# A change to a kernel

A Trainium2 kernel in raw Bass. Each change is traced through the code before it is run; then its result is given, and at the end why.

## The inputs

From the reference program:

~~~python
kernel_name = 'mk_conv_preact_d4_conv_nhwc768_r4_266d65'
~~~

The reference program's inputs, by name, type and shape:

~~~text
x: float32 [8, 32, 32, 192]
L0_conv_rope: float32 [1024, 32]
L0_conv_qkv_w: float32 [192, 576]
L0_conv_qkv_b: float32 [576]
L0_conv_proj_w: float32 [192, 192]
L0_conv_proj_b: float32 [192]
L1_conv_in_proj_w: float32 [192, 192]
L1_conv_conv_w: float32 [96, 1, 3, 3]
L1_conv_conv_b: float32 [96]
L1_conv_x_proj_w: float32 [4, 44, 96]
L1_conv_dt_projs_w: float32 [4, 96, 12]
L1_conv_dt_projs_b: float32 [4, 96]
L1_conv_A_logs: float32 [384, 16]
L1_conv_Ds: float32 [384]
L1_conv_out_norm_g: float32 [96]
L1_conv_out_norm_b: float32 [96]
L1_conv_out_proj_w: float32 [192, 96]
L2_conv_qkv_w: float32 [576, 192]
L2_conv_qkv_b: float32 [576]
L2_conv_proj_w: float32 [192, 192]
L2_conv_proj_b: float32 [192]
L2_conv_rel_pos_h: float32 [27, 16]
L2_conv_rel_pos_w: float32 [27, 16]
L3_conv_w_qkv: float32 [192, 576]
L3_conv_w_out: float32 [192, 192]
~~~

## The kernel

This version passes the check below. Parts that the changes do not touch are left out, as marked.

~~~python
from contextlib import ExitStack
import numpy as np
import concourse.bass as bass
from concourse import mybir
F32 = mybir.dt.float32
F32R = mybir.dt.float32r
BF16 = mybir.dt.bfloat16
ALU = mybir.AluOpType
ACT = mybir.ActivationFunctionType
AX = mybir.AxisListType
B, H, W, C = 8, 32, 32, 192
N = H * W
NH, HD = 12, 16
CP = 96
NC = C // CP
P = 128
NT = N // P
HF = 512
NHF = N // HF
NBUF = 4
HC = NH // NC
QR = 3 * HD
TWO = (2, 1)
THREE = (3, 2, 1)
BR = sum(THREE) * HD
DR = QR + 2 * W
VC = 32
VW = HD + 1
MR, MB = 2, 3
GROUP = 6
A_LOG_MAX = 84.0
CONSTANTS = 47
KD, NS, R = 4, 16, 12
DB = P // NS
NG = CP // DB
FOLDS = 32 // DB
BANDS = CP // 32
HSS, HCS = 3, 6
WIN = 7
KROWS = 10
PARTS = {"A": 3, "C": 3, "D": 2}
JOB_OUT = {L: 16 * n for L, n in PARTS.items()}
HEAD_IN = {"A": 16 * 2 * len(THREE), "C": 16 * 2 * len(THREE), "D": 16 * 2 * len(TWO)}
MAX_IN = {"A": 16 * MB, "C": 16 * MB, "D": 16 * MR}
OUT_IN = 16 * 2 * NHF
BACK_IN = 16 * HC
ROWS_IN = 16 * 2 * NBUF
BIG = -2.0 ** 100
FR = P // W
def constants():
    c = {}
    c["ident"] = np.eye(P, dtype=np.float32)
    ch = np.arange(CP)
    c["group"] = ((ch[:, None] // GROUP == ch[None, :] // GROUP) / GROUP).astype(np.float32)
    c["mean"] = np.full((CP, CP), 1.0 / CP, np.float32)
    rot = np.zeros((CP, CP), np.float32)
# ... lines 57 to 63 left out
    tok = np.arange(N)
    hot = np.concatenate([np.arange(H)[:, None] == tok[None, :] // W,
                          np.arange(W)[:, None] == tok[None, :] % W]).astype(np.float32)
    c["onehot"] = np.concatenate([hot, hot])
    start = np.clip(np.arange(H) - WIN // 2, 0, H - WIN)
    seen = (np.arange(H)[:, None] >= start[None, :]) & (np.arange(H)[:, None] < start[None, :] + WIN)
    far = np.where(seen, 0.0, BIG).astype(np.float32)
    c["far"] = np.concatenate([far[:, tok // W], far[:, tok % W]]).astype(np.float32)
# ... lines 72 to 83 left out
    lo[(THREE[0] + THREE[1]) * HD:, 1] = -1.0
    c["lorows"] = lo
    return c
LAYERS = ("A", "B", "C", "D")
ATTN = ("A", "C", "D")
BIASED = ("A", "C")
class Space:
    pass
class ImageSignals:
    def __init__(self, sem):
        self.x_in = sem("x_in")
        self.x_done = sem("x_done")
        self.x_out = sem("x_out")
        self.stats = sem("stats")
        self.stat_sums = sem("stat_sums")
        self.sums_used = sem("sums_used")
        self.var = sem("var")
        self.rstd = sem("rstd")
        self.xn = sem("xn")
class HeadSignals:
    def __init__(self, sem):
        self.qk_ps = sem("qk_ps")
        self.top = sem("top")
        self.low = sem("low")
        self.v_ps = sem("v_ps")
        self.v_used = sem("v_used")
        self.mt = sem("mt")
        self.nm = sem("nm")
        self.odd = sem("odd")
        self.os = sem("os")
        self.o_in = [sem(f"o_in{i}") for i in range(2)]
        self.rdn = sem("rdn")
        self.rd_out = sem("rd_out")
        self.rb_in = sem("rb_in")
        self.oc = [sem(f"oc{i}") for i in range(NC)]
        self.proj_ps = sem("proj_ps")
class LayerSignals:
    def __init__(self, sem, L):
        if L == "A":
            self.raw = sem(f"{L}_raw")
            self.rot_ps = sem(f"{L}_rot_ps")
            self.turned = sem(f"{L}_turned")
            self.cosine = sem(f"{L}_cosine")
            self.rotated = sem(f"{L}_rotated")
        if L != "D":
            self.rest = sem(f"{L}_rest")
            self.mid = sem(f"{L}_mid")
        if L == "C":
            self.rq_ps = sem(f"{L}_rq_ps")
            self.rq_hi = sem(f"{L}_rq_hi")
            self.rq = sem(f"{L}_rq")
        self.s_ps = sem(f"{L}_s_ps")
        self.mx_used = sem(f"{L}_mx_used")
        self.nm_in = sem(f"{L}_nm_in")
        self.st_ps = sem(f"{L}_st_ps")
        self.pt = sem(f"{L}_pt")
        self.pt_used = sem(f"{L}_pt_used")
        self.stored = [sem(f"{L}_stored{i}") for i in range(2)]
        self.heads = [sem(f"{L}_heads{i}") for i in range(NBUF)]
class ScanSignals:
    def __init__(self, sem, L):
# ... lines 145 to 181 left out
def allocate(nc, ctx):
    m = Space()
    def sb(stack, name, shape, dt=F32):
        return stack.enter_context(nc.sbuf_tensor(name, shape, dt))
    def ps(name, shape):
        return ctx.enter_context(nc.psum_tensor(name, shape, F32))
    m.ring = ps("ring", [P, SLOTS, N])
    m.s1 = m.ring[:, 0, :].rearrange("p (a n) -> p a n", a=2)
    m.s2 = m.ring[:, 1:SLOTS, :]
    m.px = ps("px", [P, 2, HF])
    m.x = [sb(ctx, f"x{i}", [CP, NC, N]) for i in range(2)]
# ... lines 193 to 207 left out
    for L in ATTN:
        m.w[L] = Space()
        m.w[L].qkv = sb(ctx, f"qkv_w{L}", [CP, NC, 3 * C])
        m.w[L].proj = sb(ctx, f"proj_w{L}", [CP, NC, C])
        if L in BIASED:
            m.w[L].qkb = sb(ctx, f"qk_b{L}", [CP, 4])
# ... lines 214 to 243 left out
    with ExitStack() as attn:
# ... lines 245 to 253 left out
        m.mx = [sb(attn, f"mx{i}", [P, NT]) for i in range(2)]
        m.nm = sb(attn, "nm", [NT, MR, P], F32R)
        m.nb = sb(attn, "nb", [NT, MB, P], BF16)
        m.nr = sb(attn, "nr", [NT, P])
        with ExitStack() as wide:
            m.qb = [sb(wide, f"qb{i}", [BR + MB, N], BF16) for i in range(NBUF)]
# ... lines 260 to 265 left out
                m.rs = sb(rope, "rs", [CP, N])
# ... lines 267 to 288 left out
    m.qkd = nc.dram_tensor("qk_split", (2, 2, 2, C, N), F32, kind="Internal").ap()
    m.qkp = nc.dram_tensor("qk_parts", (2, 2, 3, C, N), BF16, kind="Internal").ap()
    m.xd = {L: nc.dram_tensor(f"x_{L}", (B, NC, CP, N), F32, kind="Internal").ap() for L in LAYERS[:-1]}
    m.far = nc.dram_tensor("far_rounded", (DR - QR, N), F32, kind="Internal").ap()
    m.near = nc.dram_tensor("near_rounded", (DR - QR + MR, N), F32, kind="Internal").ap()
    m.rd = nc.dram_tensor("reciprocals", (NC, NT * HC, P), F32, kind="Internal").ap()
    def sem(name):
        return ctx.enter_context(nc.semaphore(name))
# ... lines 297 to 310 left out
    return m
def turns(L, img):
    return B * LAYERS.index(L) + img
def begin(eng, m, L):
    if L != LAYERS[0]:
        eng.wait_ge(m.i.x_out, 16 * turns(L, 0))
def load_image(sp, m, L, img, src):
    if img >= 1:
        sp.wait_ge(m.i.x_in, 16 * turns(L, img))
    if img >= 2:
        sp.wait_ge(m.i.x_out, 16 * (turns(L, img) - 1))
    sp.dma_start(m.x[img % 2][:], src[img:img + 1].rearrange("a c p n -> p (a c) n")).then_inc(m.i.x_in, 16)
def store_image(sp, m, L, img, dst):
    sp.wait_ge(m.i.x_done, NC * (turns(L, img) + 1))
    sp.dma_start(dst[img:img + 1].rearrange("a c p n -> p (a c) n"), m.x[img % 2][:]).then_inc(m.i.x_out, 16)
def norm_statistics(nc, m, x, c):
    for f in range(NHF):
        nc.vector.bn_stats(m.gn[:, c, f, :], x[:, c, f * HF:(f + 1) * HF])
def norm_moments(nc, m, turn):
    nc.vector.drain()
    for c in range(NC):
        nc.vector.bn_aggr(m.mv[:, c, :], m.gn[:, c, :, :])
    nc.vector.drain()
    nc.vector.tensor_tensor(m.gt[:], m.mv[:, :, 0], m.mv[:, :, 0], ALU.mult)
    nc.vector.drain()
    nc.vector.tensor_tensor(m.mv[:, :, 1], m.mv[:, :, 1], m.gt[:], ALU.add).then_inc(m.i.stats, 1)
def norm_variance(nc, dve, m, sums, turn):
    dve.wait_ge(m.i.stat_sums, turn + 1)
    nc.vector.tensor_copy(m.gs[:], sums.rearrange("p (c s) -> p c s", c=NC)).then_inc(m.i.sums_used, 1)
    nc.vector.drain()
    nc.vector.tensor_tensor(m.gt[:], m.gs[:, :, 0], m.gs[:, :, 0], ALU.mult)
    nc.vector.drain()
    nc.vector.tensor_tensor(m.gv[:], m.gs[:, :, 1], m.gt[:], ALU.subtract).then_inc(m.i.var, 1)
def norm_apply(nc, dve, m, x, turn):
    dve.wait_ge(m.i.rstd, turn + 1)
    for c in range(NC):
        nc.vector.tensor_scalar(m.xn[:, c, :], x[:, c, :], m.gs[:, c, 0:1], m.gr[:, c:c + 1],
                                ALU.subtract, ALU.mult).then_inc(m.i.xn, 1)
def norm_scalar(nc, act, m, turn):
    act.wait_ge(m.i.var, turn + 1)
    nc.scalar.activation(m.gl[:], m.gv[:], ACT.Ln, bias=m.eps[:, 0:1])
    nc.scalar.drain()
    nc.scalar.activation(m.gr[:], m.gl[:], ACT.Exp, scale=-0.5).then_inc(m.i.rstd, 1)
def norm_tensor(nc, pe, m, out, turn):
    pe.wait_ge(m.i.stats, turn + 1)
    nc.tensor.matmul(out, m.group[:], m.mv[:].rearrange("p c s -> p (c s)"),
                     start=True, stop=True).then_inc(m.i.stat_sums, 1)
def flat(ps):
    return ps.rearrange("p a n -> p (a n)")
SLOTS = 3
STEPS = {"A": NT, "C": NT, "D": NT // 2}
LEAD = {"A": 13, "C": 13, "D": 8}
PTB = 4
JOBS = [(0, 0), (1, 0), (0, 1), (1, 1)]
VTILES = 4
AHEAD = {"A": dict(norm=42, jobs=(48, 52, 60, 64), tokens=(54, 57)),
         "C": dict(norm=42, jobs=(48, 52, 58, 62), tokens=(54, 56)),
         "D": dict(norm=27, jobs=(32, 35, 38, 41), tokens=(34, 37))}
JOB_LAGS = {"A": dict(job=0, raw=0, rot=2, turn=2, cosine=2, sum=4, top=5, rest=6, mid=7, low=8, part=9),
            "C": dict(job=0, top=0, rest=0, mid=1, low=2, part=3),
            "D": dict(job=0, top=0, low=0, part=1)}
BEHIND = {"A": dict(reciprocal=21, back=21, spread=22, normal=22, proj=31),
          "C": dict(reciprocal=20, back=20, spread=21, normal=21, proj=29),
          "D": dict(reciprocal=13, back=13, spread=13, normal=13, proj=20)}
def per_image(L):
    return NH * STEPS[L]
def agenda(L):
    plan = {}
    def put(n, kind, img, i=0):
        plan.setdefault(n, []).append((kind, img, i))
    size, lead = per_image(L), LEAD[L]
    ahead, behind = AHEAD[L], BEHIND[L]
    for img in range(B):
        start = size * (img - 1)
        for c in range(NC):
            put(start + ahead["norm"] + c, "statistics", img, c)
        put(start + ahead["norm"] + 1, "moments", img)
        put(start + ahead["norm"] + 3, "sums", img)
        put(start + ahead["norm"] + 4, "apply", img)
        for i, n in enumerate(ahead["jobs"]):
            for kind, lag in JOB_LAGS[L].items():
                put(start + n + lag, kind, img, i)
        for i, n in enumerate(ahead["tokens"]):
            put(start + n, "tokens", img, i)
        for c, end in ((0, size * img + lead + 7 * STEPS[L] - behind["reciprocal"]), (1, size * (img + 1))):
            for kind in ("reciprocal", "back", "spread", "normal"):
                put(end + behind[kind], kind, img, c)
        for c in range(NC):
            put(size * (img + 1) + behind["proj"] + c, "proj", img, c)
        put(size * (img + 1) + behind["proj"] + 2, "leave", img)
    return plan
def turns_of(L, plan):
    return range(min(plan), max(plan) + 1)
def spans(L):
    if L == "D":
        keys = [(W * min(max(FR * t - WIN // 2, 0), H - KROWS), W * KROWS) for t in range(NT)]
        queries = [(P * min(max(t - 1, 0), NT - 3), 3 * P) for t in range(NT)]
    else:
        keys = queries = [(0, N)] * NT
    return keys, queries
def relatives(L, n):
    h, left = divmod(n + 4, STEPS[L])
    return [(h, left)] if L == "C" and 0 <= h < NH * B and left < 2 else []
def maxima_ready(L, n):
    return n % STEPS[L] == 0 and 0 < n <= per_image(L) * B
def ring(L):
    units, plan = [], agenda(L)
    total, lead = per_image(L) * B, LEAD[L]
    for n in turns_of(L, plan):
        for unit in plan.get(n, []):
            if unit[0] in ("sums", "job", "rot", "tokens", "proj"):
                units.append(unit)
        for h, axis in relatives(L, n):
            units.append(("relative", h, axis))
        if 0 <= n < total:
            units.append(("scores", n))
        if maxima_ready(L, n):
            units.append(("maxima", n // STEPS[L] - 1))
        if 0 <= n - lead < total:
            units.append(("weights", n - lead))
    return units
def slots(L):
    return {unit: i % SLOTS for i, unit in enumerate(ring(L))}
def by_image(ap, axis):
    return ap.rearrange("p (c r) -> p r c", r=H) if axis else ap.rearrange("p (r c) -> p r c", r=H)
def attn_tensor(nc, pe, m, L):
    s, a, w = m.s[L], m.a, m.w[L]
    keys, queries = spans(L)
    steps, total, lead = STEPS[L], per_image(L) * B, LEAD[L]
    images, heads = B * ATTN.index(L), NH * B * ATTN.index(L)
    units, plan = ring(L), agenda(L)
    place = {unit: i for i, unit in enumerate(units)}
    begin(pe, m, L)
    def claim(unit):
        i = place[unit]
        if i >= SLOTS:
            old = units[i - SLOTS]
            if old[0] == "scores":
                pe.wait_ge(s.mx_used, old[1] + 1)
            elif old[0] == "weights":
                pe.wait_ge(s.pt, old[1] + 1)
            elif old[0] == "maxima":
                pe.wait_ge(a.nm, heads + old[1] + 1)
            elif old[0] == "relative":
                pe.wait_ge(s.rq, 2 * old[1] + old[2] + 1)
            elif old[0] == "sums":
                pe.wait_ge(m.i.sums_used, turns(L, old[1]) + 1)
            elif old[0] == "tokens":
                pe.wait_ge(a.v_used, 2 * (images + old[1]) + old[2] + 1)
            elif old[0] == "rot":
                pe.wait_ge(s.turned, 4 * old[1] + old[2] + 1)
            elif old[0] == "proj":
                pe.wait_ge(m.i.x_done, NC * turns(L, old[1]) + old[2] + 1)
            elif L == "A":
                pe.wait_ge(s.raw, 4 * old[1] + old[2] + 1)
            elif L == "C":
                pe.wait_ge(s.rest, 4 * old[1] + old[2] + 1)
            else:
                pe.wait_ge(a.low, 4 * (images + old[1]) + old[2] + 1)
        return m.ring[:, i % SLOTS, :]
    def job(img, i):
        which, c = JOBS[i]
        out = claim(("job", img, i))
        if i == 0:
            pe.wait_ge(m.i.xn, NC * (turns(L, img) + 1))
        for f in range(NHF):
            for kc in range(NC):
                last = nc.tensor.matmul(
                    out[0:CP, f * HF:(f + 1) * HF],
                    w.qkv[:, kc, which * C + c * CP:which * C + (c + 1) * CP],
                    m.xn[:, kc, f * HF:(f + 1) * HF], start=kc == 0, stop=kc == NC - 1)
        last.then_inc(a.qk_ps, 1)
    def rotate(img, i):
        out = claim(("rot", img, i))
        pe.wait_ge(s.raw, 4 * img + i + 1)
        for f in range(NHF):
            last = nc.tensor.matmul(out[0:CP, f * HF:(f + 1) * HF], m.rot[:], m.raw[i % 2][:, f * HF:(f + 1) * HF],
                                    start=True, stop=True)
        last.then_inc(s.rot_ps, 1)
    def tokens(img, i):
        out = claim(("tokens", img, i))
        for v in range(VTILES):
            t = VTILES * i + v
            at = v // 2 * HF + v % 2 * C
            for kc in range(NC):
                last = nc.tensor.matmul(out[:, at:at + C], m.xn[:, kc, t * P:(t + 1) * P],
                                        w.qkv[:, kc, 2 * C:3 * C], start=kc == 0, stop=kc == NC - 1)
        last.then_inc(a.v_ps, 1)
    def project(img, c):
        out = claim(("proj", img, c))
        for kc in range(NC):
            if c == 0:
                pe.wait_ge(a.oc[kc], images + img + 1)
            src = m.ocm[:, kc, :] if kc else m.ocn[:]
            for f in range(NHF):
                last = nc.tensor.matmul(out[0:CP, f * HF:(f + 1) * HF], w.proj[:, kc, c * CP:(c + 1) * CP],
                                        src[:, f * HF:(f + 1) * HF], start=kc == 0, stop=kc == NC - 1)
        last.then_inc(a.proj_ps, 1)
    def arrived(h):
        pe.wait_ge(s.heads[h % NBUF], HEAD_IN[L] * (h // NBUF + 1))
    def relative(h, axis):
        out = claim(("relative", h, axis))
        if axis == 0:
            arrived(h)
        table = (m.relh, m.relw)[axis]
        qb = m.qb[h % NBUF]
        for r in range(H):
            q = qb[0:BR, r:N:W] if axis else qb[0:BR, r * W:(r + 1) * W]
            last = nc.tensor.matmul(out[0:H, r * W:(r + 1) * W], table[:, r, :], q, start=True, stop=True)
        last.then_inc(s.rq_ps, 1)
    def scores(n):
        h, i = divmod(n, steps)
        out = claim(("scores", n))
        u = h % NBUF
        if i == 0:
            if L == "C":
                pe.wait_ge(s.rq, 2 * h + 2)
            else:
                arrived(h)
            if h == 0 and L == "D":
                pe.wait_ge(m.rows_in, ROWS_IN)
        for f in range(2):
            if L == "D":
                t = 2 * i + f
                k0, nk = keys[t]
                last = nc.tensor.matmul(out[:, f * HF:f * HF + nk], m.qs[u][0:DR, t * P:(t + 1) * P],
                                        m.ks[u][0:DR, k0:k0 + nk], start=True, stop=True)
            else:
                q, half = slice(i * P, (i + 1) * P), slice(f * HF, (f + 1) * HF)
                last = nc.tensor.matmul(out[:, half], m.qb[u][0:BR, q], m.kb[u][0:BR, half],
                                        start=True, stop=L == "A")
                if L == "C":
                    last = nc.tensor.matmul(out[:, half], m.rq[u][:, q], m.hot[:, half], start=False, stop=True)
        last.then_inc(s.s_ps, 1)
    def maxima(h):
        out = claim(("maxima", h))
        pe.wait_ge(s.mx_used, steps * (h + 1))
        nc.tensor.transpose(out[0:NT, 0:P], m.mx[h % 2][:], m.ident[:]).then_inc(a.mt, 1)
    def weights(g):
        h, i = divmod(g, steps)
        out = claim(("weights", g))
        u = h % NBUF
# ... lines 553 to 562 left out
                last = nc.tensor.matmul(out[:, half], m.kb[u][:, k], m.qb[u][:, half], start=True, stop=L == "A")
# ... lines 564 to 566 left out
    def seen_by(parity, f):
        return [t for t in range(parity, NT, 2) if queries[t][0] < (f + 1) * HF and sum(queries[t]) > f * HF]
    def values(h, i):
        unit = steps * h + (i if L == "D" else 2 * i + 1)
        img, head = divmod(h, NH)
        pe.wait_ge(s.pt, unit + 1)
        if i == 0:
            if heads + h >= 2:
                pe.wait_ge(a.os, heads + h - 1)
            pe.wait_ge(a.v_used, 2 * (images + img + 1))
        for parity in range(2):
# ... lines 578 to 587 left out
        last.then_inc(s.pt_used, 1 if L == "D" else 2)
    for n in turns_of(L, plan):
        for kind, img, i in plan.get(n, []):
            if kind == "sums":
                norm_tensor(nc, pe, m, claim((kind, img, i))[0:CP, 0:2 * NC], turns(L, img))
            if kind == "job":
                job(img, i)
            if kind == "rot":
                rotate(img, i)
            if kind == "tokens":
                tokens(img, i)
            if kind == "proj":
                project(img, i)
        for h, axis in relatives(L, n):
            relative(h, axis)
        if 0 <= n < total:
            scores(n)
        if maxima_ready(L, n):
            maxima(n // steps - 1)
        g = n - lead
        if L != "D" and g % 2 == 1 and 3 <= g <= total + 1:
            values(*divmod(g // 2 - 1, steps // 2))
        if 0 <= g < total:
            weights(g)
        if L == "D" and 1 <= g <= total:
            values(*divmod(g - 1, steps))
def attn_scalar(nc, act, m, L):
    s, a, w = m.s[L], m.a, m.w[L]
    steps, total, lead = STEPS[L], per_image(L) * B, LEAD[L]
    images, heads = B * ATTN.index(L), NH * B * ATTN.index(L)
    slot, plan = slots(L), agenda(L)
    _, queries = spans(L)
    begin(act, m, L)
    def biased(out, img, i):
        which, c = JOBS[i]
        nc_bias = w.qkb[:, 2 * which + c:2 * which + c + 1]
        return nc.scalar.activation(out, m.ring[0:CP, slot[("job", img, i)], :], ACT.Identity, bias=nc_bias, scale=1.0)
    def raw(img, i):
        act.wait_ge(a.qk_ps, 4 * (images + img) + i + 1)
        if 4 * img + i >= 2:
            act.wait_ge(a.low, 4 * (images + img) + i - 1)
        biased(m.raw[i % 2][:], img, i).then_inc(s.raw, 1)
    def top(img, i):
# ... lines 631 to 633 left out
        if L == "A":
            act.wait_ge(s.rotated, 4 * img + i + 1)
            nc.scalar.activation(m.part[i % 2][:, 0, :], m.raw[i % 2][:], ACT.Copy).then_inc(a.top, 1)
        if L == "C":
            act.wait_ge(a.qk_ps, 4 * (images + img) + i + 1)
            biased(m.part[i % 2][:, 0, :], img, i).then_inc(a.top, 1)
        if L == "D":
            act.wait_ge(a.qk_ps, 4 * (images + img) + i + 1)
            nc.scalar.activation(m.hi[i % 2][:], m.ring[0:CP, slot[("job", img, i)], :], ACT.Copy).then_inc(a.top, 1)
    def mid(img, i):
        act.wait_ge(s.rest, 4 * img + i + 1)
        nc.scalar.activation(m.part[i % 2][:, 1, :], m.raw[i % 2][:], ACT.Copy).then_inc(s.mid, 1)
    def tokens(img, i):
        act.wait_ge(a.v_ps, 2 * (images + img) + i + 1)
        if img >= 2:
            act.wait_ge(s.pt_used, per_image(L) * (img - 1))
        for f in range(2):
            t = VTILES * i + 2 * f
            dst = m.vo[img % 2][:, t:t + 2, 0:NH * VW].rearrange("p a (h d) -> p a h d", h=NH)[:, :, :, 0:HD]
            psum = m.ring[:, slot[("tokens", img, i)], f * HF:f * HF + 2 * C]
            last = nc.scalar.activation(dst, psum.rearrange("p (a h d) -> p a h d", a=2, h=NH), ACT.Copy)
        last.then_inc(a.v_used, 1)
    def relative(h, axis):
        act.wait_ge(s.rq_ps, 2 * h + axis + 1)
        nc.scalar.activation(m.rq[h % NBUF][axis * H:(axis + 1) * H, :].rearrange("p (r c) -> p r c", r=H),
                             by_image(m.ring[0:H, slot[("relative", h, axis)], :], axis), ACT.Copy).then_inc(s.rq_hi, 1)
    def weights(g):
        act.wait_ge(s.st_ps, g + 1)
        if g >= PTB:
            act.wait_ge(s.pt_used, g - PTB + 1)
        ps, pt = m.ring[:, slot[("weights", g)], :], m.pt[g % PTB][:]
        if L == "D":
            nq = queries[0][1]
            ps = ps.rearrange("p (a n) -> p a n", a=2)[:, :, 0:nq]
            pt = pt[:, 0:2 * nq].rearrange("p (a n) -> p a n", a=2)
        nc.scalar.activation(pt, ps, ACT.Exp, scale=1.0 if L == "C" else HD ** -0.5).then_inc(s.pt, 1)
    def outputs(h):
        act.wait_ge(s.pt_used, steps * (h + 1))
        if heads + h >= 2:
            act.wait_ge(a.os, heads + h - 1)
        nc.scalar.activation(m.odd[h % 2][:], m.px[64:P, h % 2, :], ACT.Copy).then_inc(a.odd, 1)
    for n in turns_of(L, plan):
        for kind, img, i in plan.get(n, []):
            if kind == "sums":
                norm_scalar(nc, act, m, turns(L, img))
            if kind == "raw":
                raw(img, i)
            if kind == "top":
                top(img, i)
            if kind == "mid":
                mid(img, i)
            if kind == "tokens":
                tokens(img, i)
        for h, axis in relatives(L, n):
            relative(h, axis)
        g = n - lead
        if 0 <= g < total:
            weights(g)
        if g % steps == 1 and steps < g <= total + 1:
            outputs(g // steps - 1)
def attn_vector(nc, dve, m, L):
    s, a, w = m.s[L], m.a, m.w[L]
    steps, total, lead = STEPS[L], per_image(L) * B, LEAD[L]
    images, heads = B * ATTN.index(L), NH * B * ATTN.index(L)
    slot, plan = slots(L), agenda(L)
    keys, _ = spans(L)
    begin(dve, m, L)
    dve.wait_ge(m.rows_out, 32)
    for i in range(2):
        nc.vector.memset(m.vo[i][:], 1.0)
    if L != "D":
        for u in range(NBUF):
            nc.vector.memset(m.kb[u][BR:BR + MB, :], 1.0)
    if L == "A":
        dve.wait_ge(m.rope_in, 32)
    def turn(img, i):
        dve.wait_ge(s.rot_ps, 4 * img + i + 1)
        nc.vector.tensor_tensor(m.rs[:], m.ring[0:CP, slot[("rot", img, i)], :], m.sin[:], ALU.mult) \
            .then_inc(s.turned, 1)
    def total_of(img, i):
        dve.wait_ge(s.turned, 4 * img + i + 1)
        dve.wait_ge(s.cosine, 4 * img + i + 1)
        nc.vector.tensor_tensor(m.raw[i % 2][:], m.raw[i % 2][:], m.rs[:], ALU.add).then_inc(s.rotated, 1)
    def rest(img, i):
        which, c = JOBS[i]
        dve.wait_ge(a.top, 4 * (images + img) + i + 1)
        raw, hi = m.raw[i % 2][:], m.part[i % 2][:, 0, :]
        if L == "A":
            nc.vector.tensor_tensor(raw, raw, hi, ALU.subtract).then_inc(s.rest, 1)
        else:
            nc.vector.scalar_tensor_tensor(raw, m.ring[0:CP, slot[("job", img, i)], :],
                                           w.qkb[:, 2 * which + c:2 * which + c + 1], hi,
                                           ALU.add, ALU.subtract).then_inc(s.rest, 1)
    def low(img, i):
        if L == "D":
            dve.wait_ge(a.top, 4 * (images + img) + i + 1)
            nc.vector.tensor_tensor(m.lo[i % 2][:], m.ring[0:CP, slot[("job", img, i)], :],
                                    m.hi[i % 2][:].bitcast(F32), ALU.subtract).then_inc(a.low, 1)
        else:
            dve.wait_ge(s.mid, 4 * img + i + 1)
            nc.vector.tensor_tensor(m.part[i % 2][:, 2, :], m.raw[i % 2][:], m.part[i % 2][:, 1, :],
                                    ALU.subtract).then_inc(a.low, 1)
    def relative(h, axis):
        dve.wait_ge(s.rq_hi, 2 * h + axis + 1)
        rq = m.rq[h % NBUF]
        hi = rq[axis * H:(axis + 1) * H, :].bitcast(F32).rearrange("p (r c) -> p r c", r=H)
        lo = rq[(axis + 2) * H:(axis + 3) * H, :].rearrange("p (r c) -> p r c", r=H)
        nc.vector.tensor_tensor(lo, by_image(m.ring[0:H, slot[("relative", h, axis)], :], axis), hi,
                                ALU.subtract).then_inc(s.rq, 1)
    def scores(n):
        h, i = divmod(n, steps)
        dve.wait_ge(s.s_ps, n + 1)
        if i == 0 and heads + h >= 2:
            dve.wait_ge(a.mt, heads + h - 1)
        ps = m.ring[:, slot[("scores", n)], :]
        if L == "D":
            out = m.mx[h % 2][:, 2 * i:2 * i + 2]
            ps = ps.rearrange("p (a n) -> p a n", a=2)[:, :, 0:keys[0][1]]
        else:
            out = m.mx[h % 2][:, i:i + 1]
        nc.vector.tensor_reduce(out, ps, AX.X, ALU.max).then_inc(s.mx_used, 1)
    def negated(h):
        dve.wait_ge(a.mt, heads + h + 1)
        if h >= 1:
            dve.wait_ge(s.nm_in, MAX_IN[L] * h)
        mt = m.ring[0:NT, slot[("maxima", h)], 0:P]
        if L == "D":
            nc.vector.tensor_scalar(m.nm[:, 0, :], mt, -1.0, None, ALU.mult)
            nc.vector.drain()
            nc.vector.scalar_tensor_tensor(m.nm[:, 1, :], mt, -1.0, m.nm[:, 0, :].bitcast(F32),
                                           ALU.mult, ALU.subtract).then_inc(a.nm, 1)
        else:
            nc.vector.tensor_scalar(m.nb[:, 0, :], mt, -1.0, None, ALU.mult)
            nc.vector.drain()
            nc.vector.scalar_tensor_tensor(m.nr[:], mt, -1.0, m.nb[:, 0, :], ALU.mult, ALU.subtract)
            nc.vector.drain()
            nc.vector.tensor_copy(m.nb[:, 1, :], m.nr[:])
            nc.vector.drain()
            nc.vector.tensor_tensor(m.nb[:, 2, :], m.nr[:], m.nb[:, 1, :], ALU.subtract).then_inc(a.nm, 1)
    def outputs(h):
        dve.wait_ge(a.odd, heads + h + 1)
        if heads + h >= 2:
            dve.wait_ge(a.o_in[h % 2], OUT_IN * ((heads + h) // 2))
        nc.vector.tensor_tensor(m.os[h % 2][:], m.px[0:64, h % 2, :], m.odd[h % 2][:], ALU.add).then_inc(a.os, 1)
    def reciprocal(img, c):
        for p in range(2):
            dve.wait_ge(a.o_in[p], OUT_IN * (heads + NH * img + HC * (c + 1)) // 2)
        if images + img:
            dve.wait_ge(a.rd_out, 16 * (NC * (images + img - 1) + c + 1))
        nc.vector.reciprocal(m.rdn[c][:], m.dn[c][:]).then_inc(a.rdn, 1)
    def residual(img, c):
        x = m.x[img % 2][:, c, :]
        dve.wait_ge(a.proj_ps, NC * (images + img) + c + 1)
        psum = m.ring[0:CP, slot[("proj", img, c)], :]
        if L in BIASED:
            nc.vector.scalar_tensor_tensor(x, psum, w.pb[:, c:c + 1], x, ALU.add, ALU.add).then_inc(m.i.x_done, 1)
        else:
            nc.vector.tensor_tensor(x, psum, x, ALU.add).then_inc(m.i.x_done, 1)
    for n in turns_of(L, plan):
        if 0 <= n < total:
            scores(n)
        for kind, img, i in plan.get(n, []):
            if kind == "statistics":
                if i == 0:
                    dve.wait_ge(m.i.x_in, 16 * (turns(L, img) + 1))
                norm_statistics(nc, m, m.x[img % 2], i)
            if kind == "moments":
                norm_moments(nc, m, turns(L, img))
            if kind == "sums":
                norm_variance(nc, dve, m, m.ring[0:CP, slot[(kind, img, i)], 0:2 * NC], turns(L, img))
            if kind == "apply":
                if img:
                    dve.wait_ge(a.v_ps, 2 * (images + img))
                norm_apply(nc, dve, m, m.x[img % 2], turns(L, img))
            if kind == "turn":
                turn(img, i)
            if kind == "sum":
                total_of(img, i)
            if kind == "rest":
                rest(img, i)
            if kind == "low":
                low(img, i)
            if kind == "reciprocal":
                reciprocal(img, i)
            if kind == "proj":
                residual(img, i)
        for h, axis in relatives(L, n):
            relative(h, axis)
        if maxima_ready(L, n):
            negated(n // steps - 1)
        g = n - lead
        if g % steps == 2 and steps < g <= total + 2:
            outputs(g // steps - 1)
def attn_pool(nc, pool, m, L):
    s, a = m.s[L], m.a
    images, plan = B * ATTN.index(L), agenda(L)
    begin(pool, m, L)
    if L == "A":
        pool.wait_ge(m.rope_in, 32)
    def cosine(img, i):
        raw = m.raw[i % 2][:]
        pool.wait_ge(s.rot_ps, 4 * img + i + 1)
        nc.gpsimd.tensor_tensor(raw, raw, m.cos[:], ALU.mult).then_inc(s.cosine, 1)
    def normal(img, c):
        pool.wait_ge(a.rb_in, BACK_IN * (NC * (images + img) + c + 1))
        if c == 0 and images + img:
            pool.wait_ge(a.proj_ps, NC * (images + img))
        dst = m.ocm[:, c, :] if c else m.ocn[:]
        nc.gpsimd.tensor_tensor(dst, m.ocm[:, c, :], m.rb[:], ALU.mult).then_inc(a.oc[c], 1)
    for n in turns_of(L, plan):
        for kind, img, i in plan.get(n, []):
            if kind == "cosine":
                cosine(img, i)
            if kind == "normal":
                normal(img, i)
def attn_sync(nc, sp, m, L, x_from, x_to, d):
    s, a = m.s[L], m.a
    steps, total, lead = STEPS[L], per_image(L) * B, LEAD[L]
    images, heads = B * ATTN.index(L), NH * B * ATTN.index(L)
    plan = agenda(L)
    begin(sp, m, L)
    load_image(sp, m, L, 0, x_from)
# ... lines 856 to 864 left out
    def part(img, i):
        which, c = JOBS[i]
        rows = slice(c * CP, (c + 1) * CP)
        sp.wait_ge(a.low, 4 * (images + img) + i + 1)
        for p in range(PARTS[L]):
            if L == "D":
                src = (m.hi, m.lo)[p][i % 2][:].bitcast(F32)
                sp.dma_start(m.qkd[img % 2, which, p, rows, :], src).then_inc(s.stored[i % 2], 16)
            else:
                sp.dma_start(m.qkp[img % 2, which, p, rows, :], m.part[i % 2][:, p, :]).then_inc(s.stored[i % 2], 16)
    def load(h, jobs):
        u, row = h % NBUF, h % NH * HD
        for i in range(2):
            sp.wait_ge(s.stored[i], JOB_OUT[L] * (jobs // 2))
        if L == "D":
            sides, src, counts = (m.qs, m.ks), m.qkd, TWO
        else:
            sides, src, counts = (m.qb, m.kb), m.qkp, THREE
        for side in range(2):
            r = 0
            for p, n in enumerate(counts):
                to = sides[side][u][r * HD:(r + n) * HD, :]
                if side == 0:
                    parts = src[h // NH % 2, side, 0:n, row:row + HD, :]
                else:
                    parts = src[h // NH % 2, side, p:p + 1, row:row + HD, :].broadcast_to([n, HD, N])
                if L == "D":
                    to = to.bitcast(F32)
                sp.dma_start(to, parts).then_inc(s.heads[u], 16)
                r += n
    def maxima(h):
        sp.wait_ge(a.nm, heads + h + 1)
        u = h % NBUF
        for r in range(MR if L == "D" else MB):
            if L == "D":
                dst, src = m.qs[u][DR + r:DR + r + 1, :].bitcast(F32), m.nm[:, r, :].bitcast(F32)
            else:
                dst, src = m.qb[u][BR + r:BR + r + 1, :], m.nb[:, r, :]
            sp.dma_start(dst.rearrange("r (t n) -> r t n", t=NT), src).then_inc(s.nm_in, 16)
    def store(h):
        img, head = divmod(h, NH)
        c, i = divmod(head, HC)
        sp.wait_ge(a.os, heads + h + 1)
        if i == 0 and images + img:
            if c == 0:
                sp.wait_ge(a.oc[0], images + img)
            else:
                sp.wait_ge(a.proj_ps, NC * (images + img))
        for f in range(NHF):
            total_row = m.os[h % 2][32 * f + HD:32 * f + HD + 1, :].rearrange("r (t n) -> r t n", t=NT // 2)
            rows = slice(NT * i + NT // 2 * f, NT * i + NT // 2 * (f + 1))
            sp.dma_start(m.dn[c][rows, :], total_row).then_inc(a.o_in[h % 2], 16)
        for f in range(NHF):
            o = m.os[h % 2][32 * f:32 * f + HD, :]
            sp.dma_start(m.ocm[HD * i:HD * (i + 1), c, f * HF:(f + 1) * HF], o).then_inc(a.o_in[h % 2], 16)
    def back(img, c):
        sp.wait_ge(a.rdn, NC * (images + img) + c + 1)
        sp.dma_start(m.rd[c], m.rdn[c][:]).then_inc(a.rd_out, 16)
    def spread(img, c):
        sp.wait_ge(a.rd_out, 16 * (NC * (images + img) + c + 1))
        if c == 1:
            sp.wait_ge(a.oc[0], images + img + 1)
        elif images + img:
            sp.wait_ge(a.oc[1], images + img)
        for i in range(HC):
            src = m.rd[c:c + 1, NT * i:NT * (i + 1), :].rearrange("c t n -> c (t n)").broadcast_to([HD, N])
            sp.dma_start(m.rb[HD * i:HD * (i + 1), :], src).then_inc(a.rb_in, 16)
    jobs = 0
    for n in turns_of(L, plan):
        for kind, img, i in plan.get(n, []):
            if kind == "part":
                part(img, i)
                jobs += 1
                if img == 0 and i == 1:
                    for h in range(NBUF):
                        load(h, jobs)
            if kind == "back":
                back(img, i)
            if kind == "spread":
                spread(img, i)
            if kind == "leave":
                store_image(sp, m, L, img, x_to)
                if img + 2 < B:
                    load_image(sp, m, L, img + 2, x_from)
        if maxima_ready(L, n):
            maxima(n // steps - 1)
        h, left = divmod(n - lead, steps)
        if left == 0 and 1 <= h and h - 1 + NBUF < NH * B:
            sp.wait_ge(s.st_ps, steps * h)
            load(h - 1 + NBUF, jobs)
        if left == 2 and 1 <= h <= NH * B:
            store(h - 1)
TILES = KD * NG
PER = NG // BANDS
ORDER = [PER * band + v for v in range(PER) for band in range(BANDS)]
def scan_order(ap, k):
    return ap[:, ::-1] if k >= 2 else ap
def steps_of(ap, k, f0, f1):
    if k % 2 == 0:
        return scan_order(ap, k)[:, f0 * HF:f1 * HF]
    columns = ap.rearrange("p (h w) -> p w h", h=H)
    if k >= 2:
        columns = columns[:, ::-1, ::-1]
    return columns[:, f0 * W // 2:f1 * W // 2, :]
def scan_image_tensor(nc, pe, m, b):
    s = m.s["B"]
    turn = turns("B", b)
    norm_tensor(nc, pe, m, m.px[0:CP, 1, 0:2 * NC], turn)
    pe.wait_ge(m.i.xn, NC * turn + NC)
    for o in range(2):
        for f in range(NHF):
            for kc in range(NC):
                last = nc.tensor.matmul(m.s2[0:CP, o, f * HF:(f + 1) * HF], m.inw[:, kc, o * CP:(o + 1) * CP],
                                        m.xn[:, kc, f * HF:(f + 1) * HF], start=kc == 0, stop=kc == NC - 1)
        last.then_inc(s.xz_ps, 1)
    pe.wait_ge(s.u, b + 1)
    for f in range(NHF):
        nc.tensor.matmul(m.px[0:CP, f, :], m.diag[:], m.u[:, f * HF:(f + 1) * HF],
                         start=True, stop=False, skip_group_check=True)
    def project(k, wt, rows, f, ready):
        nc.tensor.matmul(m.s1[0:rows, f, :], wt[:, k, :], steps_of(m.u[:], k, f, f + 1),
                         start=True, stop=True).then_inc(ready, 1)
# ... lines 987 to 999 left out
    def spread_du(i, halves):
        k, j = divmod(i, NG)
        if j == 0:
            pe.wait_ge(s.du_lo, KD * b + k + 1)
        for f in halves:
            for part in range(2):
                last = nc.tensor.matmul(m.s1[:, f, :], m.spread[:, ORDER[j], :],
                                        m.duh[k % 2][:, part, f * HF:(f + 1) * HF], start=part == 0, stop=part == 1)
            last.then_inc(s.du_ps, 1)
# ... lines 1009 to 1075 left out
def scan_image_scalar(nc, act, m, b):
    s = m.s["B"]
    norm_scalar(nc, act, m, turns("B", b))
    act.wait_ge(s.xz_ps, 2 * b + 1)
    nc.scalar.activation(m.pad[:, 1:H + 1, 1:W + 1], m.s2[0:CP, 0, :].rearrange("p (h w) -> p h w", h=H),
# ... lines 1081 to 1086 left out
    def raw_dt(k, f):
        act.wait_ge(s.dtp_ps, NHF * (KD * b + k) + f + 1)
        nc.scalar.activation(m.dt[:, f * HF:(f + 1) * HF], m.s1[0:CP, f, :], ACT.Identity,
                             bias=m.dtb[:, k:k + 1]).then_inc(s.dtp_used, 1)
    def magnitude(k):
        act.wait_ge(s.dtp_used, NHF * (KD * b + k) + 2)
        nc.scalar.activation(m.t1[:], m.dt[:], ACT.Abs).then_inc(s.mag, 1)
        nc.scalar.activation(m.dt[:], m.dt[:], ACT.Relu).then_inc(s.relu, 1)
    def exponent(k):
        turn = KD * b + k
        act.wait_ge(s.mag, turn + 1)
        nc.scalar.activation(m.t1[:], m.t1[:], ACT.Exp, scale=-1.0).then_inc(s.ex, 1)
        act.wait_ge(s.ex, turn + 1)
        nc.scalar.activation(m.t0[:], m.t1[:], ACT.Copy, bias=1.0).then_inc(s.ex1, 1)
    def logarithm(k):
        turn = KD * b + k
        act.wait_ge(s.ex1, turn + 1)
        nc.scalar.activation(m.du[:], m.t0[:], ACT.Ln).then_inc(s.ln, 1)
    def copy_b(k, f):
        act.wait_ge(s.brep_ps, NHF * (KD * b + k) + f + 1)
        nc.scalar.activation(m.brep[k % 2][:, f * HF:(f + 1) * HF], m.s1[:, f, :], ACT.Copy).then_inc(s.brep, 1)
    def copy_c(k, f):
        act.wait_ge(s.crep_ps, NHF * (KD * b + k) + f + 1)
        nc.scalar.activation(m.crep[k % 2][:, f * HF:(f + 1) * HF], m.s1[:, f, :], ACT.Copy).then_inc(s.crep, 1)
    def high_dt(k):
        act.wait_ge(s.soft, 2 * (KD * b + k) + 1)
        nc.scalar.activation(m.dth[k % 2][:, 0, :], m.dt[:], ACT.Copy).then_inc(s.dt_hi, 1)
    def high_du(k):
        act.wait_ge(s.soft, 2 * (KD * b + k) + 2)
        nc.scalar.activation(m.duh[k % 2][:, 0, :], m.du[:], ACT.Copy).then_inc(s.du_hi, 1)
# ... lines 1117 to 1150 left out
    nc.scalar.activation(m.t0[:], m.s2[0:CP, 0, :], ACT.Ln, bias=m.eps[:, 0:1])
    nc.scalar.drain()
    nc.scalar.activation(m.t0[:], m.t0[:], ACT.Exp, scale=-0.5).then_inc(s.rln, 1)
def scan_image_vector(nc, dve, m, b):
    s = m.s["B"]
    turn, x = turns("B", b), m.x[b % 2]
    dve.wait_ge(m.i.x_in, 16 * turn + 16)
    for c in range(NC):
        norm_statistics(nc, m, x, c)
    norm_moments(nc, m, turn)
    norm_variance(nc, dve, m, m.px[0:CP, 1, 0:2 * NC], turn)
    norm_apply(nc, dve, m, x, turn)
    s1 = flat(m.s1[0:CP, :, :])
    nc.vector.memset(m.pad[:, 0, :], 0.0)
    nc.vector.memset(m.pad[:, H + 1, :], 0.0)
    nc.vector.memset(m.pad[:, 1:H + 1, 0:1], 0.0)
    nc.vector.memset(m.pad[:, 1:H + 1, W + 1:W + 2], 0.0)
    nc.vector.drain()
    dve.wait_ge(s.xh, b + 1)
    acc = m.t0[:].rearrange("p (h w) -> p h w", h=H)
    nc.vector.tensor_scalar(acc, m.pad[:, 0:H, 0:W], m.convw[:, 0:1], m.convb[:, 0:1], ALU.mult, ALU.add)
    for a in range(1, 9):
        nc.vector.drain()
        last = nc.vector.scalar_tensor_tensor(acc, m.pad[:, a // 3:a // 3 + H, a % 3:a % 3 + W],
                                              m.convw[:, a:a + 1], acc, ALU.mult, ALU.add)
    last.then_inc(s.u_conv, 1)
    dve.wait_ge(s.z_gate, b + 1)
    nc.vector.tensor_tensor(m.zs[:], m.s2[0:CP, 1, :], m.zs[:], ALU.mult).then_inc(s.z_used, 1)
    dve.wait_ge(s.u_gate, b + 1)
    nc.vector.tensor_tensor(m.u[:], m.t0[:], m.t1[:], ALU.mult).then_inc(s.u, 1)
    def correct(k):
        dve.wait_ge(s.ln, KD * b + k + 1)
        dve.wait_ge(s.relu, KD * b + k + 1)
        nc.vector.scalar_tensor_tensor(m.t0[:], m.t0[:], 1.0, m.t1[:], ALU.subtract, ALU.subtract)
    def tail(k):
        nc.vector.drain()
        nc.vector.tensor_tensor(m.du[:], m.du[:], m.t0[:], ALU.subtract)
    def floor(k):
        nc.vector.drain()
        nc.vector.scalar_tensor_tensor(m.du[:], m.t1[:], 0.5, m.du[:], ALU.mult, ALU.max)
    def softplus(k):
        nc.vector.drain()
        nc.vector.tensor_tensor(m.dt[:], m.dt[:], m.du[:], ALU.add).then_inc(s.soft, 1)
    def scaled(k):
        nc.vector.drain()
        du, dt = m.du, m.dt
        if k % 2:
            du, dt = du.rearrange("p (w h) -> p w h", h=H), dt.rearrange("p (w h) -> p w h", h=H)
        nc.vector.tensor_tensor(du, dt, steps_of(m.u[:], k, 0, 2), ALU.mult).then_inc(s.soft, 1)
    def low_dt(k):
        dve.wait_ge(s.dt_hi, KD * b + k + 1)
        nc.vector.tensor_tensor(m.dth[k % 2][:, 1, :], m.dt[:], m.dth[k % 2][:, 0, :].bitcast(F32), ALU.subtract) \
            .then_inc(s.dt_lo, 1)
    def low_du(k):
        dve.wait_ge(s.du_hi, KD * b + k + 1)
        nc.vector.tensor_tensor(m.duh[k % 2][:, 1, :], m.du[:], m.duh[k % 2][:, 0, :].bitcast(F32), ALU.subtract) \
            .then_inc(s.du_lo, 1)
    def input_term(i):
        k = i // NG
        if i % NG == 0:
            dve.wait_ge(s.brep, NHF * (KD * b + k + 1))
        dve.wait_ge(s.du_ps, NHF * (TILES * b + i + 1))
        if i >= HSS:
            dve.wait_ge(s.hc, TILES * b + i - HSS + 1)
        nc.vector.tensor_tensor(m.hs[i % HSS][:], flat(m.s1[:]), m.brep[k % 2][:], ALU.mult).then_inc(s.bt, 1)
    for step in (correct, tail, floor, softplus, scaled, low_dt, low_du):
        step(0)
    input_term(0)
    for i in range(TILES):
# ... lines 1220 to 1224 left out
        nc.vector.tensor_tensor_scan(m.hs[i % HSS][:], m.s2[:, i % 2, :], m.hs[i % HSS][:], 0.0,
                                     ALU.mult, ALU.add).then_inc(s.h, 1)
        if k + 1 < KD and j == 5:
            correct(k + 1)
# ... lines 1229 to 1244 left out
    nc.vector.drain()
    nc.vector.tensor_tensor(m.dt[:], m.t1[:], m.t1[:], ALU.mult).then_inc(s.sq, 1)
    dve.wait_ge(s.rln, b + 1)
    nc.vector.tensor_tensor(m.t1[:], m.t1[:], m.t0[:], ALU.mult)
    nc.vector.drain()
    nc.vector.tensor_scalar(m.t1[:], m.t1[:], m.lng[:, 0:1], m.lnb[:, 0:1], ALU.mult, ALU.add)
    nc.vector.drain()
    nc.vector.tensor_tensor(m.du[:], m.t1[:], m.zs[:], ALU.mult).then_inc(s.yz, 1)
    for c in range(NC):
        dve.wait_ge(s.out_ps, NC * b + c + 1)
        psum = s1 if c == 0 else m.s2[0:CP, 1, :]
        nc.vector.tensor_tensor(x[:, c, :], psum, x[:, c, :], ALU.add).then_inc(m.i.x_done, 1)
def scan_image_pool(nc, pool, m, b):
    s = m.s["B"]
    for i in range(TILES):
        k, j = divmod(i, NG)
        if j == 0:
            pool.wait_ge(s.crep, NHF * (KD * b + k + 1))
        pool.wait_ge(s.h, TILES * b + i + 1)
        if i >= HCS:
            pool.wait_ge(s.y, NHF * (TILES // BANDS * b + (i - HCS) // BANDS + 1))
        nc.gpsimd.tensor_tensor(m.hc[i % HCS][:], m.hs[i % HSS][:], m.crep[k % 2][:], ALU.mult).then_inc(s.hc, 1)
def scan_tensor(nc, pe, m):
    begin(pe, m, "B")
    for b in range(B):
        scan_image_tensor(nc, pe, m, b)
def scan_scalar(nc, act, m):
    begin(act, m, "B")
    for b in range(B):
        scan_image_scalar(nc, act, m, b)
def scan_vector(nc, dve, m):
    begin(dve, m, "B")
    for b in range(B):
        scan_image_vector(nc, dve, m, b)
def scan_pool(nc, pool, m):
    begin(pool, m, "B")
    for b in range(B):
        scan_image_pool(nc, pool, m, b)
def scan_sync(nc, sp, m):
    begin(sp, m, "B")
    load_image(sp, m, "B", 0, m.xd["A"])
    for b in range(B):
        if b + 1 < B:
            load_image(sp, m, "B", b + 1, m.xd["A"])
        store_image(sp, m, "B", b, m.xd["B"])
def build(nc, d, out):
    ctx = ExitStack()
    nc.disable_value_cache = True
    with ctx:
# ... lines 1294 to 1328 left out
        def _(dve):
            nc.vector.memset(m.eps[:], 1e-5)
            dve.wait_ge(m.const_in, 16 * CONSTANTS)
            nc.vector.tensor_scalar(m.arow[:], m.arow[:], A_LOG_MAX, None, ALU.min).then_inc(m.a_log, 1)
            nc.vector.tensor_copy(m.hot[:], m.hot_in[:])
            nc.vector.tensor_copy(m.far_rows[:], m.far_in[:]).then_inc(m.rounded, 1)
# ... lines 1335 to 1341 left out
            nc.vector.tensor_scalar(m.w["C"].qkb[:, 2:4], m.w["C"].qkb[:, 2:4], HD ** -0.5, None, ALU.mult)
            nc.vector.tensor_scalar(m.w["C"].qkv[:, :, C:2 * C], m.w["C"].qkv[:, :, C:2 * C], HD ** -0.5, None,
                                    ALU.mult)
# ... lines 1345 to 1349 left out
            for i, rel in enumerate((m.relh, m.relw)):
# ... lines 1351 to 1356 left out
                nc.vector.tensor_copy(rel[:], v)
            nc.vector.drain().then_inc(m.const_ready, 1)
            attn_vector(nc, dve, m, "A")
            scan_vector(nc, dve, m)
# ... lines 1361 to 1363 left out
        def _(act):
            nc.scalar.preload_act_table_set("natural_log_exp_and_others")
            act.wait_ge(m.a_log, 1)
            nc.scalar.activation(m.arow[:], m.arow[:], ACT.Exp).then_inc(m.a_exp, 1)
            act.wait_ge(m.const_ready, 1)
            attn_scalar(nc, act, m, "A")
            scan_scalar(nc, act, m)
            attn_scalar(nc, act, m, "C")
            attn_scalar(nc, act, m, "D")
# ... lines 1373 to 1387 left out
            attn_tensor(nc, pe, m, "A")
            scan_tensor(nc, pe, m)
            attn_tensor(nc, pe, m, "C")
            attn_tensor(nc, pe, m, "D")
        @block.gpsimd
        def _(pool):
            pool.wait_ge(m.const_ready, 1)
            attn_pool(nc, pool, m, "A")
            scan_pool(nc, pool, m)
            attn_pool(nc, pool, m, "C")
            attn_pool(nc, pool, m, "D")
def chunks(a):
    return a.reshape(NC, CP, -1).transpose(1, 0, 2)
def layout(i):
# ... lines 1402 to 1404 left out
    d["sin"], d["cos"] = np.tile(rope[0], (CP // HD, 1)), np.tile(rope[1], (CP // HD, 1))
# ... lines 1406 to 1408 left out
    for L, n in (("A", "L0"), ("C", "L2")):
# ... lines 1410 to 1423 left out
    d["xb_w"] = np.tile(xp[:, :, R:R + NS], (1, 1, DB))
    d["xc_w"] = np.tile(xp[:, :, R + NS:R + 2 * NS], (1, 1, DB))
# ... lines 1426 to 1432 left out
def kernel(**inputs):
    import concourse.bacc as bacc
    from concourse.bass_utils import run_bass_kernel_spmd as run
    arrays = layout({k: np.asarray(v) for k, v in inputs.items()})
    nc = bacc.Bacc("TRN2", target_bir_lowering=False, num_devices=1)
    d = {k: nc.dram_tensor(f"in_{k}", a.shape, mybir.dt.from_np(a.dtype), kind="ExternalInput").ap()
         for k, a in arrays.items()}
    out = nc.dram_tensor("out", (B, NC, CP, N), F32, kind="ExternalOutput").ap()
    build(nc, d, out)
    r = run(nc, [{f"in_{k}": a for k, a in arrays.items()}], core_ids=[0])
    return r.results[0]["out"].transpose(0, 3, 1, 2).reshape(B, H, W, C)
~~~

## The check

Each version is built for the chip and then run in the instruction-level simulator with its race detector on. The run must end, and the outputs must be finite and agree with the reference within bounds. A version can fail by a data race, a semaphore race, a deadlock, NaN or inf, wrong values, a read of memory that it has not written, or a refusal by the build. The simulator fills memory that was never written with NaN and refuses most reads of bytes that still belong to an earlier tile.

## Change 1, to the kernel above

~~~diff
--- before.py
+++ after.py
@@ -108,6 +108,7 @@
         self.v_ps = sem("v_ps")
         self.v_used = sem("v_used")
         self.mt = sem("mt")
+        self.mt_used = sem("mt_used")
         self.nm = sem("nm")
         self.odd = sem("odd")
         self.os = sem("os")
@@ -396,8 +397,8 @@
             for kind in ("reciprocal", "back", "spread", "normal"):
                 put(end + behind[kind], kind, img, c)
         for c in range(NC):
-            put(size * (img + 1) + behind["proj"] + c, "proj", img, c)
-        put(size * (img + 1) + behind["proj"] + 2, "leave", img)
+            put(size * (img + 1) + behind["proj"] + 2 * c, "proj", img, c)
+        put(size * (img + 1) + behind["proj"] + 3, "leave", img)
     return plan
 def turns_of(L, plan):
     return range(min(plan), max(plan) + 1)
@@ -450,7 +451,7 @@
             elif old[0] == "weights":
                 pe.wait_ge(s.pt, old[1] + 1)
             elif old[0] == "maxima":
-                pe.wait_ge(a.nm, heads + old[1] + 1)
+                pe.wait_ge(a.mt_used, heads + old[1] + 1)
             elif old[0] == "relative":
                 pe.wait_ge(s.rq, 2 * old[1] + old[2] + 1)
             elif old[0] == "sums":
@@ -757,15 +758,16 @@
         if h >= 1:
             dve.wait_ge(s.nm_in, MAX_IN[L] * h)
         mt = m.ring[0:NT, slot[("maxima", h)], 0:P]
+        nc.vector.tensor_scalar(m.nr[:], mt, -1.0, None, ALU.mult).then_inc(a.mt_used, 1)
+        nc.vector.drain()
         if L == "D":
-            nc.vector.tensor_scalar(m.nm[:, 0, :], mt, -1.0, None, ALU.mult)
+            nc.vector.tensor_copy(m.nm[:, 0, :], m.nr[:])
             nc.vector.drain()
-            nc.vector.scalar_tensor_tensor(m.nm[:, 1, :], mt, -1.0, m.nm[:, 0, :].bitcast(F32),
-                                           ALU.mult, ALU.subtract).then_inc(a.nm, 1)
+            nc.vector.tensor_tensor(m.nm[:, 1, :], m.nr[:], m.nm[:, 0, :].bitcast(F32), ALU.subtract).then_inc(a.nm, 1)
         else:
-            nc.vector.tensor_scalar(m.nb[:, 0, :], mt, -1.0, None, ALU.mult)
+            nc.vector.tensor_copy(m.nb[:, 0, :], m.nr[:])
             nc.vector.drain()
-            nc.vector.scalar_tensor_tensor(m.nr[:], mt, -1.0, m.nb[:, 0, :], ALU.mult, ALU.subtract)
+            nc.vector.tensor_tensor(m.nr[:], m.nr[:], m.nb[:, 0, :], ALU.subtract)
             nc.vector.drain()
             nc.vector.tensor_copy(m.nb[:, 1, :], m.nr[:])
             nc.vector.drain()
@@ -790,6 +792,17 @@
         else:
             nc.vector.tensor_tensor(x, psum, x, ALU.add).then_inc(m.i.x_done, 1)
     for n in turns_of(L, plan):
+        for kind, img, i in plan.get(n, []):
+            if kind == "sums":
+                norm_variance(nc, dve, m, m.ring[0:CP, slot[(kind, img, i)], 0:2 * NC], turns(L, img))
+            if kind == "turn":
+                turn(img, i)
+            if kind == "rest" and L == "C":
+                rest(img, i)
+            if kind == "low" and L == "D":
+                low(img, i)
+            if kind == "proj":
+                residual(img, i)
         if 0 <= n < total:
             scores(n)
         for kind, img, i in plan.get(n, []):
@@ -799,24 +812,18 @@
                 norm_statistics(nc, m, m.x[img % 2], i)
             if kind == "moments":
                 norm_moments(nc, m, turns(L, img))
-            if kind == "sums":
-                norm_variance(nc, dve, m, m.ring[0:CP, slot[(kind, img, i)], 0:2 * NC], turns(L, img))
             if kind == "apply":
                 if img:
                     dve.wait_ge(a.v_ps, 2 * (images + img))
                 norm_apply(nc, dve, m, m.x[img % 2], turns(L, img))
-            if kind == "turn":
-                turn(img, i)
             if kind == "sum":
                 total_of(img, i)
-            if kind == "rest":
+            if kind == "rest" and L == "A":
                 rest(img, i)
-            if kind == "low":
+            if kind == "low" and L != "D":
                 low(img, i)
             if kind == "reciprocal":
                 reciprocal(img, i)
-            if kind == "proj":
-                residual(img, i)
         for h, axis in relatives(L, n):
             relative(h, axis)
         if maxima_ready(L, n):
@@ -946,12 +953,12 @@
                 store_image(sp, m, L, img, x_to)
                 if img + 2 < B:
                     load_image(sp, m, L, img + 2, x_from)
-        if maxima_ready(L, n):
-            maxima(n // steps - 1)
         h, left = divmod(n - lead, steps)
         if left == 0 and 1 <= h and h - 1 + NBUF < NH * B:
             sp.wait_ge(s.st_ps, steps * h)
             load(h - 1 + NBUF, jobs)
+        if maxima_ready(L, n):
+            maxima(n // steps - 1)
         if left == 2 and 1 <= h <= NH * B:
             store(h - 1)
 TILES = KD * NG
~~~

### Trace

1. The hunks in diff order.
   - `HeadSignals`: one new semaphore, `mt_used`.
   - `agenda`: the two "proj" units move from turns +0, +1 to +0, +2, and "leave" from +2 to +3. Ring slots of the units that the second "proj" moves past shift.
   - `claim`: the PE frees a "maxima" slot on `a.mt_used` instead of `a.nm`.
   - `negated`: one read of PSUM `mt` into `m.nr`, then everything is derived from `m.nr`. Layer D now also uses `m.nr`.
   - DVE turn loop: "sums", "turn", C's "rest", D's "low" and "proj" run before `scores(n)`; A's "rest" and the A/C "low" stay after it.
   - SP turn loop: `load` moves ahead of `maxima`.
   - Partly left out: `allocate`, `top`, `weights`, `values`, `ScanSignals`; nothing is guessed about them.

2. The new semaphore's counts. `tensor_scalar(m.nr[:], mt, ...).then_inc(a.mt_used, 1)` runs once per head in A, C and D. The claim waits for `heads + old[1] + 1`, with `heads` = 0, 96, 192. The first head in A gives 1; head 95 of C gives 96+95+1 = 192; the last head of D gives 288. Each equals the increments made by then, all from one DVE queue, so no other increment can meet the wait.

3. Is the slot freed too early? After the change, the only reader of `mt` is that first `tensor_scalar`; the later operations read `m.nr` and `m.nb` or `m.nm`. The increment sits on the reading instruction, and the Trainium skill's PSUM page says engine-attached updates fire on completion. A matmul into the slot therefore follows the read.

4. Does `m.nr` exist in D, and is it free when written? `m.nr = sb(attn, "nr", [NT, P])` is entered in `attn`, before `wide` opens, so closing `wide` cannot hand its bytes out. It is fp32 [8,128], the shape of `mt`. Head h's first write follows `dve.wait_ge(s.nm_in, MAX_IN[L] * h)`. Those DMAs were issued after `a.nm` from head h-1, and `a.nm` sits on that head's last reader of `m.nr`. For h = 0 of a later layer, `begin` waits for the previous layer's stored images, and the old reader lies far back on the same queue. No overlap remains.

5. Read-after-write inside `negated`. The Vector page warns that same-engine order alone does not make such a read safe. Here `drain` stands after the write of `m.nr`, after the copy into `nm[:,0]` or `nb[:,0]`, after the in-place subtract, and after `nb[:,1]`. Each consumer sits behind one.

   Values: the top is the rounding of -mt, and the remainder is -mt minus the top, as before. `tensor_copy` to bf16 or F32R is a dtype conversion, and every DVE instruction here has at most one PSUM input.

6. What did the PE lose with `a.nm`? That wait released a ring slot. The split rows pass through SP, which still waits `a.nm` in `maxima(h)` before its DMAs. DVE's reuse of `m.mx` is ordered by `a.mt`, unchanged. The wait of `weights` on arriving rows lies in left-out lines that the diff does not touch.

7. Can DVE now block before `scores(n)` on something that needs `scores(n)`?
   - sums: the PE emits it before scores in the turn. In A at turn 45 the preceding units are scores 44 and weights 31, so the claim needs only earlier work; its `m.i.stats` came at turn 43.
   - turn: A's job 0 at 48 gives rot at 50. It needs `s.raw`, which ACT produces from job 48, and an older slot. At turn 54, rot 1 and tokens 0 precede scores 54; the tokens claim is three back, scores 53. DVE has finished that.
   - rest in C at turn 52: the PE order is job, relative, scores, weights. ACT's top heads its turn and needs `qk_ps` of that job. ACT's turn 51 needs weights 38, whose claim goes back to scores 50. None needs scores 52.
   - low in D at turn 32: the same shape; job three back is weights 22.

8. Proj asks for the longest chain. In A, the last head of an image gives `store` at size+15, reciprocal at +21, back at +21, spread and normal at +22; the PE projects at +31. SP's waits up to +22 include `maxima` at +16 and `load` at +21, which needs `st_ps` from turn +20. Pool's normal needs only `rb_in` and older projections. All end before DVE blocks at +31. In D the numbers are store +10, reciprocal to normal +13, proj +20. The chain closes.

9. New spacing of proj. Residual 1 is at +33 in A, +31 in C, +22 in D; "leave" follows one turn later, and `store_image` waits `x_done` for both channels. The reload of that `m.x` buffer waits `x_out`. Statistics come at +42 or +27, behind `x_in`. The claim for an old proj waits `NC * turns + i + 1`, matching residual order. C at 29: proj 0's three-back unit is relative 0 of turn 28, freed by `s.rq` at DVE turn 28; weights 16 waits for proj 0, whose residual precedes scores 29. At the end, `turns_of` reaches the new maximum.

   `ring` and `attn_tensor` walk the same plan order, and every reader looks slots up by unit, so no stale slot index arises.

10. The moved DVE work and shared buffers. In A, `m.rs` is written at 50, 54, 62, 66 and read at 52, 56, 64, 68, never in one turn. C's `rest` writes `m.raw[i % 2]` after `low` of job i-2, which itself waited `s.mid`. `gt` and `gs` keep their drains within the norm functions.

11. SP swap. For A and C, loads fall at n ≡ 5 mod 8 and maxima at n ≡ 0, so only D changes. At n = 4k, SP waits `st_ps >= 4*(k-2)`, met by weights 4k-9 in PE turn 4k-1. That needs maxima of head k-3, sent at turn 4k-8. The delayed maxima of head k-1 is first needed by weights at turn 4k+4. For k = 5: `st_ps` 12 comes at turn 19, and head 4's maxima is needed at 24. No cycle forms; `load(k+1)` and `maxima(k-1)` touch different `u`.

12. Forecast: no fault stands. The riskiest new access is the PE's overwrite of a maxima slot before the split finishes; it is closed by `mt_used` on the sole reader of `mt`. The riskiest order, residual before scores, is closed by the turn numbers of step 8. The version should pass.

Verdict before the run: it passes the check (chance of passing: 90 in 100).

### Result

The version failed with a data race.

~~~text
RaceCondition: Single-core race (core 0)
WRITE(rs) without proper synchronization with prior op READ(rs) which is DVE instruction #45, but this WRITE is only synchronized with DVE instructions through #44.
Prior Instruction I-6100 : DVE TensorTensor wait:S[A_cosine]>=1 out=[dt.float32@raw0_set:[[1024, 96], [1, 1024]]] in=[dt.float32@raw0_set:[[1024, 96], [1, 1024]], dt.float32@rs_set:[[1024, 96], [1, 1024]]] op=AluOpType.add  update:S[A_rotated]++1
Current Instruction I-6102 : DVE TensorTensor wait:S[A_rot_ps]>=2 out=[dt.float32@rs_set:[[1024, 96], [1, 1024]]] in=[dt.float32@ring_set+1024:[[3072, 96], [1, 1024]], dt.float32@sin_set:[[1024, 96], [1, 1024]]] op=AluOpType.mult  update:S[A_turned]++1
~~~

## Trying a fix

I-6100, the prior operation, is `total_of(0, 0)`: it reads `m.rs`, is DVE #45 and increments `A_rotated`. I-6102, the current operation, is `turn(0, 1)`; its `A_rot_ps>=2` covers the PE but not that read. Job 0 (48) puts `sum` at 52 and `rest` at 54; job 1 (52) puts `turn` at 54. `rest(0)` formerly ran first: its `a.top` wait passed through ACT's wait on `s.rotated`, covering #45. Change 1 hoisted `turn` above `rest`. Step 10 separated turn numbers, but queue order does not complete a read. Job 3's `turn` and job 2's `rest` meet likewise at 66. The overwrite needs completion of the preceding `sum`; a wait on `s.rotated` inside `turn` covers every job and keeps the hoist.

~~~diff
--- before.py
+++ after.py
@@ -709,4 +709,6 @@
         dve.wait_ge(m.rope_in, 32)
     def turn(img, i):
+        if 4 * img + i:
+            dve.wait_ge(s.rotated, 4 * img + i)
         dve.wait_ge(s.rot_ps, 4 * img + i + 1)
         nc.vector.tensor_tensor(m.rs[:], m.ring[0:CP, slot[("rot", img, i)], :], m.sin[:], ALU.mult) \
~~~

Before job q writes `m.rs`, `s.rotated >= q` completes all q earlier sums. The last of them precedes job q's turn on DVE (52 before 54, 56 before 62, 64 before 66), so the wait cannot need later DVE work. The first job has nothing to wait for. No increment, slot or buffer is added. The remaining risk is another ordering that the early stop hid, perhaps through left-out waits in C or D; recounting the printed hoists found none. Chance of passing: 88 in 100.

The patched version passed the check.

The run confirms that the wait on `s.rotated` in `turn` closes the report and that the check finds no further fault behind it; the patched version was not run on a chip. It cures the fault with a real ordering and keeps the hoist. It gives up only issuing `turn` before the preceding sum has completed. Another place to mend was the first loop, with A's `rest` hoisted ahead of `turn`, or `turn` left below it; neither was run.

## Why change 1 failed

The deciding rule comes from the checker's message: a buffer that one compute instruction of an engine reads, and a later one of that engine overwrites without itself reading it, needs an observed completion of its earlier reader, and a place further back in the queue is not one. Before the change, `agenda` listing job 0 before job 1 protected `m.rs`, since the neighbouring `rest` carried the wait. Harm on a chip is not shown here: the stale values that the Trainium skill's Vector page reports are from a read after a write on one engine, and this case is a write after a read.

The trace in hindsight. Step 10 went wrong: "`m.rs` is written at 50, 54, 62, 66 and read at 52, 56, 64, 68, never in one turn". The numbers are right, but different turns on one queue were taken as an ordering, although issue order was the only thing shown.

The step did not ask which semaphore told `turn` that `total_of` had finished. Looking for it would have led to a neighbour in the same turn, which the hunk had just moved `turn` ahead of. Step 7 examined the moved `turn` only for deadlock.

Step 5 cited the same-engine warning for read-after-write alone. Step 4's phrase "the old reader lies far back on the same queue" is the same weak kind of reason, though the `begin` wait stands there too. Step 12's forecast fell with step 10.

To carry over. When a change reorders operations on one engine, find for each reused buffer the wait or drain that proved the earlier reader complete, including one carried indirectly by a neighbouring operation, and check that it still comes before the overwrite.
